# Reordering of the start-up phase: weight and step loads, PE warm-up, first x-products, bias spreading and the first Strassen operand sums

A Trainium2 kernel in Tile, reviewed for correctness before it was run.

## The reference

~~~python
import numpy as np
import jax
import jax.numpy as jnp
def _softmax(x, axis=-1):
    return jax.nn.softmax(x, axis=axis)
def _gelu(x):
    return jax.nn.gelu(x, approximate=True)
def _silu(x):
    return jax.nn.silu(x)
def _sigmoid(x):
    return jax.nn.sigmoid(x)
def _layernorm(x, axis=-1, eps=1e-05):
    m = jnp.mean(x, axis=axis, keepdims=True)
    v = jnp.var(x, axis=axis, keepdims=True)
    return (x - m) / jnp.sqrt(v + eps)
def _scatter_add(tgt, idx, src, axis=0):
    return tgt.at[idx].add(src)
def _segment_sum(src, seg, n):
    return jax.ops.segment_sum(src, seg, n)
kernel_name = 'mk_cond_resid_d1_seqx_r2_fb1bed'
def setup_inputs(seed: int=0):
    np.random.seed(seed)
    _w = jnp.asarray
    def _rec_inputs():
        import jax
        import jax.numpy as jnp
        _rk = jax.random.key(seed)
        x = -0.000125 + 0.9999 * jax.random.normal(jax.random.fold_in(_rk, 1), (64, 128, 512), jnp.float32)
        _lenS = 128 - jax.random.randint(jax.random.fold_in(_rk, 7), (64,), 0, max(1, 128 // 4) + 1, jnp.int32)
        _lenS2 = 128 - jax.random.randint(jax.random.fold_in(_rk, 8), (64,), 0, max(1, 128 // 4) + 1, jnp.int32)
        cond_1024 = -0.00493535 + 1.00056 * jax.random.normal(jax.random.fold_in(_rk, 11), (64, 512), jnp.float32)
        return (x, cond_1024)
    x, cond_1024 = _rec_inputs()
    def _L0_cond_setup():
        import jax, jax.numpy as jnp
        import numpy as np
        INPUT_DIM = 512
        HIDDEN_DIM = 512
        CHUNK_SIZE = 4
        def _linear_params(key, fan_in, fan_out):
            kw, kb = jax.random.split(key)
            bound = 1.0 / np.sqrt(fan_in)
            W = jax.random.uniform(kw, (fan_in, fan_out), jnp.float32, -bound, bound)
            b = jax.random.uniform(kb, (fan_out,), jnp.float32, -bound, bound)
            return (W, b)
        def _gru_forward(x, h0, Wz, bz, Wr, br, Wh, bh, Wp, bp):
            B, T, D = x.shape
            t = jnp.arange(T)
            do_prop = ((t + 1) % CHUNK_SIZE == 0) & (t < T - 1)
            xs = jnp.transpose(x, (1, 0, 2))
            def step(h, inp):
                x_t, prop = inp
                comb = jnp.concatenate([x_t, h], axis=-1)
                z = jax.nn.sigmoid(comb @ Wz + bz)
                r = jax.nn.sigmoid(comb @ Wr + br)
                comb2 = jnp.concatenate([x_t, r * h], axis=-1)
                h_cand = jnp.tanh(comb2 @ Wh + bh)
                h_new = (1.0 - z) * h + z * h_cand
                h_next = jnp.where(prop, jnp.tanh(h_new @ Wp + bp), h_new)
                return (h_next, h_new)
            _, ys = jax.lax.scan(step, h0, (xs, do_prop))
            return jnp.transpose(ys, (1, 0, 2))
        key = jax.random.key(seed)
        ks = jax.random.split(key, 6)
        x = jax.random.normal(ks[0], (64, 256, INPUT_DIM), jnp.float32)
        h0 = jax.random.normal(ks[1], (64, HIDDEN_DIM), jnp.float32)
        Wz, bz = _linear_params(ks[2], INPUT_DIM + HIDDEN_DIM, HIDDEN_DIM)
        Wr, br = _linear_params(ks[3], INPUT_DIM + HIDDEN_DIM, HIDDEN_DIM)
        Wh, bh = _linear_params(ks[4], INPUT_DIM + HIDDEN_DIM, HIDDEN_DIM)
        Wp, bp = _linear_params(ks[5], HIDDEN_DIM, HIDDEN_DIM)
        return {'x': x, 'h0': h0, 'Wz': Wz, 'bz': bz, 'Wr': Wr, 'br': br, 'Wh': Wh, 'bh': bh, 'Wp': Wp, 'bp': bp}
    _L0_cond_all = _L0_cond_setup()
    _L0_cond_in = {k: v for k, v in _L0_cond_all.items() if k in ('Wz', 'bz', 'Wr', 'br', 'Wh', 'bh', 'Wp', 'bp')}
    del _L0_cond_all
    return {'x': x, 'cond_1024': cond_1024, 'L0_cond_Wz': _L0_cond_in['Wz'], 'L0_cond_bz': _L0_cond_in['bz'], 'L0_cond_Wr': _L0_cond_in['Wr'], 'L0_cond_br': _L0_cond_in['br'], 'L0_cond_Wh': _L0_cond_in['Wh'], 'L0_cond_bh': _L0_cond_in['bh'], 'L0_cond_Wp': _L0_cond_in['Wp'], 'L0_cond_bp': _L0_cond_in['bp']}
def reference(x, cond_1024, L0_cond_Wz, L0_cond_bz, L0_cond_Wr, L0_cond_br, L0_cond_Wh, L0_cond_bh, L0_cond_Wp, L0_cond_bp):
    import jax
    import jax.numpy as jnp
    def _L0_cond_ref(x, h0, Wz, bz, Wr, br, Wh, bh, Wp, bp):
        import jax, jax.numpy as jnp
        import numpy as np
        INPUT_DIM = 512
        HIDDEN_DIM = 512
        CHUNK_SIZE = 4
        def _linear_params(key, fan_in, fan_out):
            kw, kb = jax.random.split(key)
            bound = 1.0 / np.sqrt(fan_in)
            W = jax.random.uniform(kw, (fan_in, fan_out), jnp.float32, -bound, bound)
            b = jax.random.uniform(kb, (fan_out,), jnp.float32, -bound, bound)
            return (W, b)
        def _gru_forward(x, h0, Wz, bz, Wr, br, Wh, bh, Wp, bp):
            B, T, D = x.shape
            t = jnp.arange(T)
            do_prop = ((t + 1) % CHUNK_SIZE == 0) & (t < T - 1)
            xs = jnp.transpose(x, (1, 0, 2))
            def step(h, inp):
                x_t, prop = inp
                comb = jnp.concatenate([x_t, h], axis=-1)
                z = jax.nn.sigmoid(comb @ Wz + bz)
                r = jax.nn.sigmoid(comb @ Wr + br)
                comb2 = jnp.concatenate([x_t, r * h], axis=-1)
                h_cand = jnp.tanh(comb2 @ Wh + bh)
                h_new = (1.0 - z) * h + z * h_cand
                h_next = jnp.where(prop, jnp.tanh(h_new @ Wp + bp), h_new)
                return (h_next, h_new)
            _, ys = jax.lax.scan(step, h0, (xs, do_prop))
            return jnp.transpose(ys, (1, 0, 2))
        return _gru_forward(x, h0, Wz, bz, Wr, br, Wh, bh, Wp, bp)
    x = x + _L0_cond_ref(x, cond_1024, L0_cond_Wz, L0_cond_bz, L0_cond_Wr, L0_cond_br, L0_cond_Wh, L0_cond_bh, L0_cond_Wp, L0_cond_bp)
    return x
_drawn_inputs = setup_inputs
def setup_inputs(seed=0):
    import zlib
    import numpy as np
    out = dict(_drawn_inputs(seed))
    spreads = {}
    factors = {'L0_cond_bz': 28.431,
     'L0_cond_Wr': 23.515,
     'L0_cond_br': 64.0,
     'L0_cond_bh': 4.394,
     'L0_cond_bp': 7.723}
    for name, (base, spread) in spreads.items():
        noise = np.random.default_rng([zlib.crc32(name.encode()), seed]).standard_normal(out[name].shape)
        drawn = base * np.exp(spread * noise) if base else spread * noise
        out[name] = jnp.asarray(drawn.astype(out[name].dtype))
    for name, factor in factors.items():
        out[name] = (out[name] * factor).astype(out[name].dtype)
    return out
~~~

## The kernel before

This version passed the check below.

~~~python
from contextlib import ExitStack
import concourse.bass as bass
import concourse.tile as tile
from concourse import mybir
from concourse.bass import ts
from concourse.masks import make_identity
from concourse._compat import with_exitstack
F32 = mybir.dt.float32
BF16 = mybir.dt.bfloat16
U16 = mybir.dt.uint16
AF = mybir.ActivationFunctionType
ALU = mybir.AluOpType
PSUM = bass.MemoryType.PSUM
@with_exitstack
def kernel_body(
    ctx: ExitStack,
    tc: tile.TileContext,
    x: bass.AP,
    h0: bass.AP,
    Wz: bass.AP,
    bz: bass.AP,
    Wr: bass.AP,
    br: bass.AP,
    Wh: bass.AP,
    bh: bass.AP,
    Wp: bass.AP,
    bp: bass.AP,
    out: bass.AP,
):
    nc = tc.nc
    B, T, D = x.shape
    H = h0.shape[1]
    P = 128
    S = 2
    V = B // S
    NQ = P // V
    J = H // NQ
    C = 2
    K = D // P
    Q4 = 4
    CHUNK = 4
    FIRST = 2
    LAST = T // Q4 - 1
    R, Z, H_ = range(3)
    assert V * NQ == P and D == H and J == P and T % 8 == 0
    const = ctx.enter_context(tc.tile_pool(name="const", bufs=1))
    xrp = ctx.enter_context(tc.tile_pool(name="xr", bufs=2))
    one = ctx.enter_context(tc.tile_pool(name="one", bufs=1))
    xtp = ctx.enter_context(tc.tile_pool(name="xt", bufs=2))
    mbp = ctx.enter_context(tc.tile_pool(name="mb", bufs=3))
    two = ctx.enter_context(tc.tile_pool(name="two", bufs=2))
    ps_c = ctx.enter_context(tc.tile_pool(name="ps_c", bufs=1, space=PSUM))
    ctx.enter_context(tc.manual_schedule())
    zeros = one.tile([P, 4 * J], BF16, tag="cq", name="zeros")
    nc.vector.memset(zeros, 0.0)
    ones = const.tile([1, V], F32, name="ones")
    nc.gpsimd.memset(ones, 1.0)
    wx = const.tile([P, K, 3, H], F32, name="wx")
    wh = [const.tile([P, K, H], F32, name=f"wh_{i}") for i in range(3)]
    wp = const.tile([P, K, H], F32, name="wp")
    tw_all = const.tile([P, 3, S * NQ * 3 * J // 2], F32, name="tw")
    tw = {
        n: tw_all[:, n - 2].rearrange("p (a q g u) -> p a q g u", a=S, q=NQ, g=3) for n in (2, 3, 4)
    }
    d5 = const.tile([P, S, NQ, 3, J // 2], F32, name="d5")
    din = const.tile([P, 3, NQ, 3, J // 4], F32, name="din")
    tt = const.tile([P, 7, 3, NQ, 3, J // 4], F32, name="tt")
    gates_in = (Wr, Wz, Wh)
    bias_row = tt.rearrange("p a b c d e -> p (a b c d e)")[0:1, : 3 * H].rearrange(
        "p (i n) -> p i n", i=3
    )
    def part(q):
        return slice(q * V, (q + 1) * V)
    def load_x(tile_, t0, n, j=0, engs=(nc.sync, nc.sync)):
        for h in range(S):
            for q in (0, 2, 1, 3):
                engs[q // 2].dma_start(
                    out=tile_[part(q), j : j + n, h, :], in_=x[ts(h, V), t0 : t0 + n, ts(q, J)]
                )
    def load_w(wt, w, k0=0, k1=K, engs=(nc.sync, nc.sync)):
        for q in (0, 2, 1, 3):
            engs[q // 2].dma_start(
                out=wt[part(q), k0:k1, :],
                in_=w[q * P + k0 * V : q * P + k1 * V, :].rearrange("(k e) n -> e k n", e=V),
            )
    both_queues = (nc.sync, nc.scalar)
    xr = {}
    def new_xr(g):
        xr[g] = xrp.tile([P, Q4, S, J], F32, tag="xr", name=f"xr_{g}")
    def load_step(t, engs=both_queues):
        for q in (0, 2, 1, 3):
            engs[q // 2].dma_start(
                out=xr[0][part(q), t], in_=x[:, t, ts(q, J)].rearrange("(h b) u -> b h u", h=S)
            )
    def load_wx(i, k0, k1):
        nc.sync.dma_start(
            out=wx[:, k0:k1, i, :],
            in_=gates_in[i][:D].rearrange("(p k) n -> p k n", k=K)[:, k0:k1],
        )
    h_init = two.tile([P, S, J], F32, tag="h", name="h_init")
    bias_x = const.tile([P, C, S, 3, J // 2], F32, name="bias_x")
    bias_p = const.tile([P, S, J], F32, name="bias_p")
    new_xr(0)
    load_step(0)
    load_wx(R, 0, 1)
    load_wx(R, 1, 2)
    load_step(1, (nc.scalar, nc.scalar))
    for i, b in enumerate((br, bh, bz)):
        nc.gpsimd.dma_start(out=bias_row[:, i, :], in_=b.rearrange("(o n) -> o n", o=1))
    load_wx(R, 2, K)
    dummy = const.tile([1, 1], F32, name="dummy")
    nc.scalar.activation(dummy, ones[:, 0:1], AF.Sigmoid)
    for i in (Z, H_):
        load_wx(i, 0, K)
    load_step(2, (nc.scalar, nc.scalar))
    held = const.tile([1, 1], F32, name="held")
    nc.gpsimd.tensor_copy(held, wx[0:1, 2, R, 0:1])
    for h in range(S):
        nc.gpsimd.dma_start(
            out=h_init[:, h, :],
            in_=h0[ts(h, V), :].rearrange("b (q j) -> q b j", q=NQ),
        )
    def load_wh(i):
        load_w(wh[i], gates_in[i][D:], engs=both_queues)
    xs = {}
    def load_xs(g):
        if g * Q4 < T:
            xs[g] = one.tile([P, Q4, S, J], F32, tag=f"xs{g % 2}", name=f"xs_{g}")
            load_x(xs[g], g * Q4, Q4)
    def later_loads():
        new_xr(1)
        load_x(xr[1], Q4, Q4)
        load_xs(2)
        load_w(wp, Wp)
        for q in range(NQ):
            nc.sync.dma_start(
                out=bias_p[part(q)],
                in_=bp.rearrange("(o d c j) -> c o d j", o=1, d=2, c=2)[q % 2].broadcast_to(
                    [V, S, J]
                ),
            )
    P_ = 3
    rec = [ps_c.tile([P, 2, 2, J], F32, name=f"rec_{n}") for n in ("0", "1", "z")]
    z = rec[2][:, 1]
    def gate_ps(i, h):
        return rec[2][:, 0] if i == Z else rec[h][:, 0 if i == R else 1]
    scratch = [ps_c.tile([P, 4 * J], F32, name=f"scratch_{n}") for n in "qraxy"]
    q_ps, r_ps, a_ps, *x_two = (
        s[:, : 3 * J].rearrange("p (m h v) -> p m h v", m=2, h=S) for s in scratch
    )
    q_bank, r_bank, a_bank, *x_banks = range(5)
    r_ = scratch[r_bank][:, 3 * J :]
    def quarters(v):
        return v.rearrange("p n (d c j) -> p c n d j", d=2, c=2)
    def spread(bank, rows, which):
        bank = bank.rearrange("p (i d j) -> p i d j", i=2, d=2)
        for h in range(S):
            for c in range(2):
                nc.tensor.matmul(
                    bank[part(2 * h + c), 0 : len(which)],
                    lhsT=ones,
                    rhs=quarters(bias_row[:, rows])[:, c],
                    start=True,
                    stop=True,
                )
        for j, i in enumerate(which):
            nc.scalar.copy(
                bias_x[:, :, :, i, :].rearrange("p n d u -> p d n u"),
                bank[:, j].rearrange("p d (n u) -> p d n u", n=C),
            )
    bias0 = bias_x[:, 0]
    bias_d = const.tile([P, S, 3, J // 2], F32, name="bias_d")
    def idle(n):
        for i in range(n):
            nc.tensor.matmul(
                rec[i // NQ % 3].rearrange("p a d n -> p (a d n)")[part(i % NQ)],
                lhsT=zeros[:, :V],
                rhs=zeros,
                start=True,
                stop=True,
            )
    def products(ps, h, left, rhs, start=False):
        for c in range(2):
            nc.tensor.matmul(
                ps[part(2 * h + c)],
                lhsT=left,
                rhs=rhs(c),
                start=start,
                stop=True,
                skip_group_check=True,
            )
    def gate(i, h, lT, w):
        for k in range(K):
            products(gate_ps(i, h), h, lT[:, h, ts(k, V)], lambda c: quarters(w)[:, c, k])
            yield S * J
    def product(ps, h, lT, w, k, start=False):
        c0, s0 = divmod(k, C)
        products(
            ps.rearrange("p (d j) -> p d j", d=2),
            h,
            lT[:, c0, s0 * B + h * V : s0 * B + (h + 1) * V],
            lambda c: quarters(w)[:, c, k],
            start,
        )
    def crossed(dst, h, i, func):
        for d in range(2):
            nc.scalar.activation(dst[ts(d, 2 * V)], gate_ps(i, h)[ts(h, 2 * V), d, :], func)
    def turn(dst, src):
        nc.vector.transpose(out=dst, in_=src)
    def new_T(tag, name):
        return two.tile([P, S, P], F32, tag=tag, name=name)
    xT = {}
    def join_x(g, i):
        if g * Q4 >= T:
            return
        if g not in xT:
            xT[g] = xtp.tile([P, Q4, C, P], F32, tag="xT", name=f"xT_{g}")
        src = xr[g] if g < FIRST else xs[g]
        nc.vector.transpose(
            out=xT[g][:, i].rearrange("p c (a h b) -> p h (c a) b", a=S, h=S),
            in_=src[:, i].rearrange("p h (e k) -> p h k e", k=K),
        )
    def outer(kb, nb, ka):
        return wx[:, kb * S + ka, :, :].rearrange("p g (q n u) -> p n q g u", q=NQ, n=C)[:, nb]
    OPERAND = {
        1: lambda ka: outer(0, 0, ka),
        2: lambda ka: outer(1, 0, ka),
        3: lambda ka: outer(1, 1, ka),
        4: lambda ka: tw[4][:, ka],
        5: lambda ka: d5[:, ka],
        6: lambda ka: tw[2][:, ka],
        7: lambda ka: tw[3][:, ka],
    }
    def inner(i, ka, na):
        return OPERAND[i](ka)[:, :, :, ts(na, J // 4)]
    def leftover(i):
        return din[:, i - 1] if i <= 3 else inner(i, 0, 1)
    def factor(i, j):
        return {
            1: lambda: inner(i, 0, 0),
            2: lambda: inner(i, 1, 0),
            3: lambda: inner(i, 1, 1),
            4: lambda: tt[:, i - 1, 2],
            5: lambda: leftover(i),
            6: lambda: tt[:, i - 1, 0],
            7: lambda: tt[:, i - 1, 1],
        }[j]()
    def sum_outer(n):
        for ka in range(S):
            if n == 3:
                nc.gpsimd.tensor_sub(tw[3][:, ka], outer(1, 1, ka), outer(0, 1, ka))
            elif n == 2:
                nc.gpsimd.tensor_add(tw[2][:, ka], tw[3][:, ka], outer(0, 0, ka))
            else:
                nc.gpsimd.tensor_sub(tw[4][:, ka], outer(1, 0, ka), tw[2][:, ka])
    def sum_outer_1(eng):
        for ka in range(S):
            eng.tensor_sub(d5[:, ka], outer(0, 1, ka), outer(0, 0, ka))
    def sum_inner(i, eng, gates=slice(0, 3)):
        def of(v):
            return v[:, :, gates]
        t = [of(tt[:, i - 1, n]) for n in range(3)]
        v = {ab: of(inner(i, *ab)) for ab in ((0, 0), (0, 1), (1, 0), (1, 1))}
        eng.tensor_sub(t[1], v[1, 1], v[0, 1])
        eng.tensor_add(t[0], t[1], v[0, 0])
        eng.tensor_sub(t[2], v[1, 0], t[0])
        eng.tensor_sub(of(leftover(i)), v[0, 1], v[0, 0])
    sx = {}
    def four(dst, top, low):
        half = B
        left, right = (lambda v: v[..., :half]), (lambda v: v[..., half:])
        nc.gpsimd.tensor_add(dst[0], left(low), right(low))
        nc.gpsimd.tensor_sub(dst[1], dst[0], left(top))
        nc.gpsimd.tensor_sub(dst[2], left(top), left(low))
        nc.gpsimd.tensor_sub(dst[3], right(top), dst[1])
    def sum_raw12(g):
        v = xT[g]
        sx[g, 12] = one.tile([P, 4, C, B], F32, tag="s12r", name=f"s12r_{g}")
        four([sx[g, 12][:, n] for n in range(4)], v[:, 0], v[:, 1])
    def sum_raw34(g):
        v = xT[g]
        sx[g, 34] = one.tile([P, 4, C, B], F32, tag="s73", name=f"s34r_{g}")
        four([sx[g, 34][:, n] for n in range(4)], v[:, 2], v[:, 3])
    def sum_raw4(g):
        v = xT[g]
        sx[g, 4] = one.tile([P, 4, B], F32, tag="s4r", name=f"s4r_{g}")
        four([sx[g, 4][:, n] for n in range(4)], v[:, 2, 1], v[:, 3, 1])
    def sum_s12(g):
        v = xT[g]
        o = sx[g, "o12"] = one.tile([P, 2, 2, P], F32, tag="o12", name=f"o12_{g}")
        nc.gpsimd.tensor_add(o[:, 0], v[:, 2:4, 0, :], v[:, 2:4, 1, :])
        nc.gpsimd.tensor_sub(o[:, 1], o[:, 0], v[:, 0:2, 0, :])
        s = sx[g, 56] = one.tile([P, 4, 2, B], F32, tag="s56", name=f"s56_{g}")
        four([s[:, n] for n in range(4)], o[:, :, 0], o[:, :, 1])
    def sum_s34(g):
        v = xT[g]
        o = sx[g, "o34"] = one.tile([P, 2, 2, P], F32, tag="o34", name=f"o34_{g}")
        nc.gpsimd.tensor_sub(o[:, 0], v[:, 0:2, 0, :], v[:, 2:4, 0, :])
        nc.gpsimd.tensor_sub(o[:, 1], v[:, 0:2, 1, :], sx[g, "o12"][:, 1])
        s = sx[g, 73] = one.tile([P, 4, 2, B], F32, tag="s73", name=f"s73_{g}")
        four([s[:, n] for n in range(4)], o[:, :, 0], o[:, :, 1])
    def lhs(g, i, j):
        if i in (1, 2):
            rows, s = (xT[g][:, 0, i - 1], xT[g][:, 1, i - 1]), lambda n: sx[g, 12][:, n, i - 1]
        elif i in (8, 9):
            rows, s = (xT[g][:, 2, i - 8], xT[g][:, 3, i - 8]), lambda n: sx[g, 34][:, n, i - 8]
        elif i == 4:
            rows, s = (xT[g][:, 2, 1], xT[g][:, 3, 1]), lambda n: sx[g, 4][:, n]
        else:
            key, tab, n0 = {
                5: ("o12", 56, 0), 6: ("o12", 56, 1), 7: ("o34", 73, 0), 3: ("o34", 73, 1)
            }[i]
            o = sx[g, key][:, n0]
            rows, s = (o[:, 0], o[:, 1]), lambda n: sx[g, tab][:, n, n0]
        if j in (1, 2):
            return rows[0][:, ts(j - 1, B)]
        if j == 4:
            return rows[1][:, ts(1, B)]
        return s({5: 0, 6: 1, 7: 2, 3: 3}[j])
    cp = {}
    G = {}
    def new_cp(q):
        if q not in cp:
            cp[q] = one.tile([P, C, 2, S, 3, J // 2], F32, tag=f"cp{q % 2}", name=f"cp_{q}")
            for b in range(2):
                G[2 * q + b] = cp[q][:, :, b]
    def seed(i, t, h):
        if t < T:
            rows = slice(None) if i == Z else ts(h, 2 * V)
            nc.scalar.copy(
                gate_ps(i, h)[rows].rearrange("p d (c n) -> p d c n", c=C),
                G[t][rows, :, :, i, :].rearrange("p c d n -> p d c n"),
            )
    queue = []
    place = [0, 0]
    reader = {}
    def put(units):
        for unit, cols, bank, end, read in units:
            queue.append((unit, cols, reader.get(bank, -1), end))
            for b in read:
                reader[b] = len(queue) - 1
    def fill(n, h):
        for _ in range(n):
            if place[h] == len(queue):
                return
            unit, cols, after, end = queue[place[h]]
            while h == 0 and after >= place[1]:
                yield 0
            unit(h)
            yield cols
            place[h] += 1
            if h == 1 and end is not None:
                end()
    def banks(t):
        first, second = scratch[:2] if t % 2 == 0 else scratch[2:4]
        return (first[:, : S * J], first[:, S * J :], second[:, : S * J])
    def add_bias(t, gates):
        new_cp(t // 2)
        for i in gates:
            nc.vector.tensor_add(
                G[t][:, :, :, i, :],
                banks(t)[i].rearrange("p (h c n) -> p c h n", h=S, c=C),
                bias_x[:, :, :, i, :],
            )
    def plain_unit(t, e, k, start, end=None, gates=()):
        g, i = divmod(t, Q4)
        bank = (q_bank, q_bank, r_bank) if t % 2 == 0 else (a_bank, a_bank, x_banks[0])
        return (
            lambda h: product(banks(t)[e], h, xT[g][:, i], wx[:, :, e, :], k, start and e != Z),
            S * J,
            bank[e],
            end,
            {bank[e] for e in gates},
        )
    def plain(t, gates=(R, Z, H_)):
        order = [(e, k) for e in gates for k in range(K)]
        if t == Q4 - 1:
            order = [(e, k) for k in range(K) for e in gates]
        return [
            plain_unit(
                t,
                e,
                k,
                k == 0,
                *((lambda: add_bias(t, gates), gates) if t > 1 and (e, k) == order[-1] else ()),
            )
            for e, k in order
        ]
    MB = {}
    TERMS = {8: ((8, 1),), 9: ((9, 2),), 10: ((1, 5), (2, 3)), 11: ((8, 5), (9, 3))}
    def terms(i):
        return TERMS.get(i, ((i, i),))
    def batch(n, ms):
        def runs(ps):
            return ps.rearrange("p m h (g u) -> p m (h g) u", g=3)
        def unit(h, ps, m, j, e, start):
            g, i = ms[m]
            x_, w_ = terms(i)[e]
            right = factor(w_, j)
            products(
                ps[:, m].rearrange("p d (g u) -> p d g u", g=3),
                h,
                lhs(g, x_, j)[:, ts(h, V)],
                lambda c: right[:, c::2],
                start and m == 0 and e == 0,
            )
        def units(ps, j, start):
            return [
                lambda h, m=m, e=e: unit(h, ps, m, j, e, start)
                for m, (_, i) in enumerate(ms)
                for e in range(len(terms(i)))
            ]
        nm = len(ms)
        what = f"{ms[0][0]}_{ms[0][1]}"
        def blocks(b, a):
            return MB[what][:, :nm, b].rearrange("p m h g (a u) -> p m a (h g) u", a=2)[:, :, a]
        def copied(tag, name, ps):
            c = one.tile([P, 2, S, 3 * J // 4], F32, tag=tag, name=f"{name}_{what}")
            nc.scalar.copy(c[:, :nm], ps[:, :nm])
            return c
        x_ps, x_bank = x_two[len(T2) % 2], x_banks[len(T2) % 2]
        T2[what] = q1 = q2 = None
        def end_x():
            MB[what] = mbp.tile([P, 2, 2, S, 3, J // 2], F32, tag="mb", name=f"mb_{what}")
            for m, (g, i) in enumerate(ms):
                M[g, i] = MB[what][:, m]
            T2[what] = copied("cx", "cx", x_ps)
        def end_q():
            nonlocal q1
            q1 = copied("cq", "cq", q_ps)
        def end_r():
            nc.vector.tensor_add(T2[what][:, :nm], r_ps[:, :nm], T2[what][:, :nm])
            nc.vector.tensor_add(blocks(0, 0), runs(a_ps[:, :nm]), runs(q1[:, :nm]))
        def end_q2():
            nonlocal q2
            q2 = copied("cq", "cq2", q_ps)
            nc.vector.tensor_add(blocks(1, 1), runs(q_ps[:, :nm]), runs(T2[what][:, :nm]))
        def end_r2():
            nc.vector.tensor_add(blocks(0, 1), runs(r_ps[:, :nm]), runs(q2[:, :nm]))
            nc.vector.tensor_add(blocks(1, 0), runs(x_ps[:, :nm]), runs(q2[:, :nm]))
        seq = []
        for ps, bank, j, start, end, read in (
            (a_ps, a_bank, 2, True, None, ()),
            (x_ps, x_bank, 7, True, end_x, (x_bank,)),
            (q_ps, q_bank, 1, True, end_q, (q_bank,)),
            (r_ps, r_bank, 5, True, end_r, (r_bank, a_bank)),
            (x_ps, x_bank, 4, False, None, ()),
            (q_ps, q_bank, 6, False, end_q2, (q_bank,)),
            (r_ps, r_bank, 3, False, end_r2, (r_bank, x_bank)),
        ):
            us = units(ps, j, start)
            seq += [(u, 3 * J // 2, bank, None, ()) for u in us[:-1]]
            seq.append((us[-1], 3 * J // 2, bank, end, read))
        return seq
    M = {}
    T2 = {}
    def batches(g):
        if g * Q4 >= T:
            return []
        ms = [(g, i) for i in (1, 2, 6, 5, 7, 3, 4)]
        if g + 1 < LAST:
            ms += [(g + 1, i) for i in (1, 6, 2, 5, 3, 7, 4)]
        else:
            ms.pop()
        return sum((batch((g, n), ms[2 * n : 2 * n + 2]) for n in range(7) if 2 * n < len(ms)), [])
    def flat(v):
        return v.rearrange("p b h g u -> p (b h g u)")
    def add(dst, a, b):
        nc.gpsimd.tensor_add(dst, a, b)
    def with_bias(g, i, v):
        m = M[g, i].rearrange("p b d g u -> p b (d g u)")
        v = v.rearrange("p d g u -> p (d g u)")
        nc.gpsimd.tensor_add(m, m, v.unsqueeze(1).to_broadcast([P, 2, 3 * J]))
    def c_block(g, a, nb):
        new_cp(2 * g + a)
        return flat(cp[2 * g + a][:, nb])
    def m_(g, i):
        return flat(M[g, i])
    def outer_1(g):
        with_bias(g, 1, bias0)
    def outer_c11(g):
        add(c_block(g, 0, 0), m_(g, 1), m_(g, 2))
    def outer_u1(g):
        add(m_(g, 6), m_(g, 6), m_(g, 1))
    def outer_5(g):
        with_bias(g, 5, bias_d)
        add(c_block(g, 0, 1), m_(g, 6), m_(g, 5))
    def outer_c12(g):
        add(c_block(g, 0, 1), c_block(g, 0, 1), m_(g, 3))
    def outer_u2(g):
        add(m_(g, 7), m_(g, 7), m_(g, 6))
    def outer_c22(g):
        add(c_block(g, 1, 1), m_(g, 7), m_(g, 5))
    def outer_c21(g):
        add(c_block(g, 1, 0), m_(g, 7), m_(g, 4))
    def pair_left(a, p1, p2, g=1):
        with_bias(g, p2, bias0)
        add(c_block(g, a, 0), m_(g, p1), m_(g, p2))
    def pair_right(a, p1, x_, g=1):
        with_bias(g, x_, bias_x[:, 1])
        add(c_block(g, a, 1), m_(g, p1), m_(g, x_))
    PLACES = (
        (1, 7, 6), (1, 7, 0), (6, 8, 0), (6, 8, 0), (1, 8, 5), (1, 7, 0), (6, 8, 0), (6, 6, 0),
    )
    HEAD = {0: (4, 6, 0), 1: (8, 6, 0), 2: (16, 12, 0), 3: (8, 6, 8), 4: (6, 8, 0)}
    TAIL = {
        T - 10: (5, 9, 0), T - 9: (1, 7, 5), T - 8: (1, 7, 0), T - 7: (1, 5, 0), T - 6: (0, 5, 0),
        T - 5: (0, 4, 3), T - 4: (0, 5, 0), T - 3: (0, 4, 0), T - 2: (0, 4, 0), T - 1: (0, 0, 0),
    }
    def both(n):
        for _ in range(n):
            for h in range(S):
                for _ in fill(1, h):
                    pass
    def now(units):
        put(units)
        both(len(units))
    first = {i: [plain(t, (i,)) for t in range(2)] for i in (R, Z, H_)}
    idle(36)
    spread(scratch[3], slice(0, 2), (R, H_))
    spread(scratch[1], slice(2, 3), (Z,))
    join_x(0, 0)
    now(first[R][0])
    join_x(0, 1)
    nc.gpsimd.tensor_sub(bias_d, bias_x[:, 1], bias0)
    load_wh(R)
    now(first[R][1])
    for t in range(2):
        add_bias(t, (R,))
    for h in range(S):
        seed(R, 0, h)
    load_step(3, (nc.scalar, nc.scalar))
    now(sum(first[Z], []))
    for i in (1, 2):
        sum_inner(i, nc.vector, slice(0, 2))
    for t in range(2):
        add_bias(t, (Z,))
    seed(Z, 0, 0)
    hT = new_T("hT", "hT_init")
    for h in range(S):
        turn(hT[:, h, :], h_init[:, h, :])
    load_wh(Z)
    join_x(0, 2)
    for i in (1, 2):
        sum_inner(i, nc.vector, slice(2, 3))
    now(sum(first[H_], []))
    for t in range(2):
        add_bias(t, (H_,))
    join_x(0, 3)
    sum_outer_1(nc.vector)
    nc.gpsimd.tensor_copy(held, d5[0:1, 1, 0, 0, 0:1])
    for i in (3, 5):
        sum_inner(i, nc.gpsimd)
    sum_outer(3)
    load_wh(H_)
    later_loads()
    put(plain(2, (R, Z)) + plain(3) + plain(2, (H_,)))
    both(6)
    state = {0: (h_init, hT)}
    made = {}
    def shared(t, name, new):
        if (t, name) not in made:
            made[t, name] = new()
        return made[t, name]
    def new_two(name, t):
        return shared(t, name, lambda: two.tile([P, S, J], F32, tag=name, name=f"{name}_{t}"))
    def new_turned(tag, name, t):
        return shared(t, name, lambda: new_T(tag, f"{name}_{t}"))
    def begin(t):
        u = (t - 3) % 8
        even = FIRST + 2 * ((t - 3) // 8)
        if t == 1:
            put(batch((1, 0), [(1, 1), (1, 2)]))
        elif t == 2:
            put(batch((1, 1), [(1, 10), (1, 11)]) + batch((1, 2), [(1, 8), (1, 9)]))
        elif t == 3:
            put(batches(FIRST))
        elif u == 7:
            put(batches(even + 2))
        if t == T - 10:
            put(
                batch((LAST, 0), [(LAST - 1, 4), (LAST, 1)])
                + batch((LAST, 1), [(LAST, 2), (LAST, 10)])
                + plain(T - 1, (R,))[:2]
                + plain(T - 2)
                + plain(T - 1, (R,))[2:]
                + plain(T - 1, (H_,))
                + plain(T - 1, (Z,))
            )
    def behind_r(t, duo, u):
        odd = FIRST + 2 * duo + 1
        if t == 2:
            pair_left(0, 1, 2)
            sum_inner(7, nc.gpsimd)
        elif t == 3:
            pair_right(0, 1, 10)
        if t == 4:
            sum_inner(4, nc.gpsimd)
        if u == 0 and duo >= 1 and odd - 2 < LAST:
            outer_u2(odd - 2)
    def join(t, duo, u, n):
        even, odd = FIRST + 2 * duo, FIRST + 2 * duo + 1
        if t == 1:
            join_x(1, 2 + n)
        elif t == 2:
            join_x(2, n)
        elif t == 4:
            join_x(3, 2 * n)
            join_x(3, 2 * n + 1)
        elif n == 0:
            if duo >= 0 and u in (5, 6):
                join_x(even + 2, u - 5)
            elif duo >= 0 and u == 7:
                join_x(even + 2, 2)
                join_x(even + 2, 3)
            elif duo >= 1 and u == 1:
                join_x(odd, 0)
                join_x(odd, 1)
            elif duo >= 1 and u in (2, 3):
                join_x(odd, u)
    def behind_step(t, duo, u, h_new):
        g, j = divmod(t, Q4)
        even, odd = FIRST + 2 * duo, FIRST + 2 * duo + 1
        if t == T - 7:
            pair_left(0, 1, 2, LAST)
            pair_right(0, 1, 10, LAST)
        if t == 0:
            sum_outer(2)
            sum_outer(4)
        if t == 3:
            pair_left(1, 8, 9)
            pair_right(1, 8, 11)
        if duo >= 0:
            if u == 0 and duo >= 1 and odd - 2 < LAST:
                outer_c22(odd - 2)
                outer_c21(odd - 2)
            if even * Q4 < T:
                if u == 0:
                    sum_s34(even)
                elif u == 1:
                    outer_1(even)
                    outer_c11(even)
                    sum_raw12(odd)
                elif u == 2:
                    outer_u1(even)
                    outer_5(even)
                    sum_raw4(even)
                elif u == 3:
                    outer_c12(even)
                    outer_u2(even)
                    outer_c22(even)
                    if odd < LAST:
                        sum_s12(odd)
                elif u == 4:
                    if odd < LAST:
                        sum_s34(odd)
                    outer_c21(even)
                    if odd < LAST:
                        outer_1(odd)
                elif u == 5 and odd < LAST:
                    sum_raw4(odd)
                elif u == 6 and odd < LAST:
                    outer_u1(odd)
                    outer_c11(odd)
                elif u == 7 and odd < LAST:
                    outer_5(odd)
                    outer_c12(odd)
        if duo >= -1 and (even + 2) * Q4 < T:
            if t == 2 or (u == 6 and duo >= 0):
                sum_raw12(even + 2)
            if u == 7:
                sum_s12(even + 2)
        if t < T - 1:
            nc.gpsimd.tensor_add(xr[g][:, j], xr[g][:, j], h_new)
        n = 0
        if t >= T - CHUNK:
            n = 3 if t == T - 2 else 0
        elif j == Q4 - 1:
            n = 4
        if n:
            for h in range(S):
                for q in range(NQ):
                    nc.sync.dma_start(
                        out=out[ts(h, V), t - n + 1 : t + 1, ts(q, J)],
                        in_=xr[g][part(q), j - n + 1 : j + 1, h, :],
                    )
        if j == 1 and g >= 1 and (g + 1) * Q4 < T:
            new_xr(g + 1)
            load_x(xr[g + 1], (g + 1) * Q4, Q4)
        if t in (1, 2):
            load_xs(t + 2)
        if duo >= 0:
            if u == 3:
                load_xs(odd + 2)
            elif u == 7:
                load_xs(even + 4)
    def half(h):
        for t in range(T):
            g, j = divmod(t, Q4)
            prop = j == CHUNK - 1 and t < T - 1
            last = t == T - 1
            duo, u = divmod(t - 3, 8)
            places = HEAD.get(t) or TAIL.get(t) or PLACES[u]
            if h == 0:
                begin(t)
            h_old, hT = state[t]
            yield from gate(R, h, hT, wh[R])
            if h == 1:
                behind_r(t, duo, u)
            rh, rhT = new_two("rh", t), new_turned("rhT", "rhT", t)
            crossed(r_, h, R, AF.Sigmoid)
            nc.vector.tensor_mul(rh[:, h, :], r_, h_old[:, h, :])
            turn(rhT[:, h, :], rh[:, h, :])
            if t not in (3, T - 5):
                seed(R, t + 1, h)
            if last or t == 0:
                seed(H_, t, h)
            if h == 1:
                join(t, duo, u, 0)
            if t == 0:
                yield from fill(2 * K, h)
            yield from gate(Z, h, hT, wh[Z])
            keep = new_two("keep", t)
            if h == 1:
                for i in range(S):
                    crossed(z[:, i, :], i, Z, AF.Sigmoid)
                nc.vector.scalar_tensor_tensor(
                    out=keep, in0=z, scalar=1.0, in1=h_old, op0=ALU.subtract, op1=ALU.mult
                )
                join(t, duo, u, 1)
                if t == 1:
                    sum_raw34(1)
                    sum_inner(6, nc.gpsimd)
                if last:
                    nc.gpsimd.tensor_sub(xr[g][:, j], xr[g][:, j], keep)
                if t == 0:
                    join_x(1, 0)
                    join_x(1, 1)
                    sum_raw12(1)
                if t == 2:
                    for n in range(2, 4):
                        join_x(2, n)
            yield from fill(places[0], h)
            yield from gate(H_, h, rhT, wh[H_])
            h_new = new_two("h", t)
            cand = new_two("c", t)
            crossed(cand[:, h, :], h, H_, AF.Tanh)
            c = z[:, h, :]
            nc.vector.tensor_mul(c, cand[:, h, :], c)
            if last:
                o = xr[g][:, j, h, :]
                nc.vector.tensor_add(o, c, o)
                (nc.sync, nc.scalar)[h].dma_start(
                    out=out[ts(h, V), t, :].rearrange("b (q n) -> q b n", q=NQ), in_=o
                )
                return
            hT = new_turned("hT", "hT", t)
            nc.vector.tensor_sub(h_new[:, h, :], c, keep[:, h, :])
            turn(hT[:, h, :], h_new[:, h, :])
            if prop:
                nc.scalar.copy(gate_ps(P_, h)[ts(h, 2 * V)], bias_p[ts(h, 2 * V)])
            elif t < T - 2:
                seed(H_, t + 1, h)
            if h == 1 and t != T - 2:
                seed(Z, t + 1, 0)
            state[t + 1] = h_new, hT
            yield from fill(places[1], h)
            if h == 1 and t == T - 2:
                seed(Z, t + 1, 0)
            if prop:
                yield from gate(P_, h, hT, wp)
                h_next = new_two("hprop", t)
                hT = new_turned("hT", "hpT", t)
                crossed(h_next[:, h, :], h, P_, AF.Tanh)
                turn(hT[:, h, :], h_next[:, h, :])
                if t in (3, T - 5):
                    seed(R, t + 1, h)
                seed(H_, t + 1, h)
                state[t + 1] = h_next, hT
                yield from fill(places[2], h)
            if h == 1:
                behind_step(t, duo, u, h_new)
    LAG = 700
    halves = [half(0), half(1)]
    at = [0, LAG]
    live = [True, True]
    while any(live):
        h = 0 if live[0] and (not live[1] or at[0] <= at[1]) else 1
        cost = next(halves[h], None)
        if cost is None:
            live[h] = False
        elif cost == 0:
            at[1] += next(halves[1], 0)
        else:
            at[h] += cost
_INS = [
    "x",
    "cond_1024",
    "L0_cond_Wz",
    "L0_cond_bz",
    "L0_cond_Wr",
    "L0_cond_br",
    "L0_cond_Wh",
    "L0_cond_bh",
    "L0_cond_Wp",
    "L0_cond_bp",
]
_OUTS = [((64, 128, 512), "float32")]
def kernel(**inputs):
    import numpy as _np
    import concourse.bacc as _bacc
    import concourse.tile as _tile
    from concourse import mybir as _mybir
    from concourse.bass_utils import run_bass_kernel_spmd as _run
    nc = _bacc.Bacc("TRN2", target_bir_lowering=False, num_devices=1)
    arrays, args = {}, []
    for name in _INS:
        a = _np.ascontiguousarray(inputs[name])
        arrays[f"in_{name}_dram"] = a
        args.append(nc.dram_tensor(f"in_{name}_dram", a.shape, _mybir.dt.from_np(a.dtype), kind="ExternalInput").ap())
    for i, (shape, dtype) in enumerate(_OUTS):
        dt = _mybir.dt.from_np(_np.dtype(dtype))
        args.append(nc.dram_tensor(f"out_{i}_dram", shape, dt, kind="ExternalOutput").ap())
    with _tile.TileContext(nc) as tc:
        kernel_body(tc, *args)
    r = _run(nc, [arrays], core_ids=[0])
    got = tuple(r.results[0][f"out_{i}_dram"] for i in range(len(_OUTS)))
    return got[0]
~~~

## The change

The change shortens the start of the recurrent kernel. It merges the first two R weight loads, moves the step-2 load to the sync queue, and starts the R and Z x-products straight after a slightly longer PE warm-up instead of behind the bias broadcasts. The biases are spread over the partitions later, R and H first and Z just before it is added, using scratch banks that are still idle. The operand sums for products 1 and 2 move earlier on VectorE, and the sums for product 7 move one step later on GpSimd.

~~~diff
--- before.py
+++ after.py
@@ -101,19 +101,18 @@
     bias_x = const.tile([P, C, S, 3, J // 2], F32, name="bias_x")
     bias_p = const.tile([P, S, J], F32, name="bias_p")
     new_xr(0)
     load_step(0)
-    load_wx(R, 0, 1)
-    load_wx(R, 1, 2)
+    load_wx(R, 0, 2)
     load_step(1, (nc.scalar, nc.scalar))
     for i, b in enumerate((br, bh, bz)):
         nc.gpsimd.dma_start(out=bias_row[:, i, :], in_=b.rearrange("(o n) -> o n", o=1))
     load_wx(R, 2, K)
     dummy = const.tile([1, 1], F32, name="dummy")
     nc.scalar.activation(dummy, ones[:, 0:1], AF.Sigmoid)
     for i in (Z, H_):
         load_wx(i, 0, K)
-    load_step(2, (nc.scalar, nc.scalar))
+    load_step(2, (nc.sync, nc.sync))
     held = const.tile([1, 1], F32, name="held")
     nc.gpsimd.tensor_copy(held, wx[0:1, 2, R, 0:1])
     for h in range(S):
         nc.gpsimd.dma_start(
@@ -515,25 +514,26 @@
     def now(units):
         put(units)
         both(len(units))
     first = {i: [plain(t, (i,)) for t in range(2)] for i in (R, Z, H_)}
-    idle(36)
-    spread(scratch[3], slice(0, 2), (R, H_))
-    spread(scratch[1], slice(2, 3), (Z,))
+    idle(48)
     join_x(0, 0)
     now(first[R][0])
     join_x(0, 1)
+    now(first[R][1])
+    now(first[Z][0])
+    for i in (1, 2):
+        sum_inner(i, nc.vector, slice(0, 2))
+    spread(scratch[3], slice(0, 2), (R, H_))
     nc.gpsimd.tensor_sub(bias_d, bias_x[:, 1], bias0)
     load_wh(R)
-    now(first[R][1])
+    now(first[Z][1])
     for t in range(2):
         add_bias(t, (R,))
     for h in range(S):
         seed(R, 0, h)
+    spread(scratch[4], slice(2, 3), (Z,))
     load_step(3, (nc.scalar, nc.scalar))
-    now(sum(first[Z], []))
-    for i in (1, 2):
-        sum_inner(i, nc.vector, slice(0, 2))
     for t in range(2):
         add_bias(t, (Z,))
     seed(Z, 0, 0)
     hT = new_T("hT", "hT_init")
@@ -590,11 +590,11 @@
     def behind_r(t, duo, u):
         odd = FIRST + 2 * duo + 1
         if t == 2:
             pair_left(0, 1, 2)
-            sum_inner(7, nc.gpsimd)
         elif t == 3:
             pair_right(0, 1, 10)
+            sum_inner(7, nc.gpsimd)
         if t == 4:
             sum_inner(4, nc.gpsimd)
         if u == 0 and duo >= 1 and odd - 2 < LAST:
             outer_u2(odd - 2)
~~~

## The check

The check is the build for the chip, then a run in the instruction-level simulator with its race detector on. The run must end, and the outputs must be finite and agree with the reference within bounds. The ways it can end:

A. it passes
B. a data race: two accesses to the same memory (SBUF, PSUM or DRAM) that nothing orders, a PSUM bank conflict among them
C. a semaphore race: a wait that different increments can meet, or an increment or clear that is not ordered with a wait and can change what the wait sees
D. deadlock or hang: instructions wait on each other for ever, whether the build finds the cycle, the simulator stops, or the run times out
E. NaN or inf turns up in an output or on the way
F. wrong values: finite, but they differ from the reference by more than the check allows
G. a read of memory that was never written or still holds another tile's data, or an access out of bounds
H. the build refuses the kernel: no space, an operand or instruction that the hardware rules do not allow, or a check of the builder such as low-precision accumulation
I. the chip stops the program with an error

## The review, before the run

The least trusted place is the new order around `spread`, `sum_inner` and `bias_d`. Tile orders accesses as the code states them, so a wrong statement order is kept faithfully.

**1. `bias_d` reads a part of `bias_x` that nothing has written.**
- `bias_x` is `[P, C, S, 3, J // 2]`. `spread(scratch[3], slice(0, 2), (R, H_))` fills only gate indices 0 and 2.
- The next statement is `nc.gpsimd.tensor_sub(bias_d, bias_x[:, 1], bias0)`. It reads all three gates of both halves.
- Gate Z is written only by `spread(scratch[4], slice(2, 3), (Z,))`, after `now(first[Z][1])`, the R `add_bias` calls and the R seeds. The old code ran both spreads before the subtraction.
- `bias_x` is the only tile of its tag in the `const` pool, which is opened first, so no earlier tile lent it bytes. The Z part is never-written memory, which the simulator fills with NaN.
- 2 × 64 of the 384 values per partition of `bias_d` become NaN. The later Z spread is a write after this read and is ordered behind it, so it cannot repair anything.
- `outer_5` adds `bias_d` through `with_bias(g, 5, bias_d)`, first at t = 5 (u = 2). From there NaN goes into `cp`, `seed(Z, ...)`, the sigmoid, the state and the output. A per-instruction check would stop at the subtraction itself.

**2. `bias_row` is overwritten before it is read.**
- It is a view of partition 0 of `tt`, floats 0 to 1535. Each `tt[:, i-1, n]` holds 4·3·32 = 384 floats, so the view covers `tt[:, 0, 0..2]` (0–1151) and `tt[:, 1, 0]` (1152–1535).
- `sum_inner(1)` and `sum_inner(2)` with `slice(0, 2)` write 64 of every 96 floats there. 1024 of the 1536 bias values are lost.
- Both spreads now follow these sums, so br, bh and bz all arrive corrupted. The old code called `sum_inner` after both spreads.
- Tile makes the spread matmuls wait for VectorE, so this is no race. The values are finite but wrong, and large: br is scaled by 64 and Wr by 23.5. Alone it would fail the comparison.

**Checked and found safe**
- Z products: `start and e != Z` leaves the Z columns' written-bits clear after R's k = 0 start in the same bank. R[0] precedes Z[0] in q, and R[1] precedes Z[1] in a. Z therefore overwrites first and then adds.
- Spread banks: `scratch[3]` and `scratch[4]` are unused at that moment. H of t = 1 writes `scratch[3]` later with a start, after the ScalarE copies.
- `idle(48)`: twelve rounds over four quadrants and three `rec` banks; every group is closed before the seeds.
- `load_wx(R, 0, 2)` covers the same bytes as the two loads it replaces, and `load_step(2)` only changes queue.
- `sum_inner(7)` at t = 3: 18 queued units drain in t = 0 and 14 in t = 1. At t = 2, 28 of 42 drain, leaving 14. Step 3 runs those 14 plus 8 of `batches(FIRST)`, and step 4 runs 14 more. Product 7 is in the third batch (units 28 and up), reached at t = 5, so its operands exist in time.
- Waits: PE waits for VectorE (`sum_inner`), which waits for DMAs; ScalarE waits for PE; GpSimd waits for ScalarE. There is no cycle, and slot counts are unchanged.
- Bank collisions and semaphores: all generated by Tile, with no manual counts.

The only doubt is how the failure shows: as NaN produced at `bias_d`, or as a reported read of unwritten bytes. The wrong biases would show only in the final comparison, so they come later.

A 2%, B 1%, C 1%, D 2%, E 50%, F 11%, G 31%, H 1%, I 1%.

Forecast: E.

## The result

The version read memory that it had not written, or went out of bounds.

~~~text
RuntimeError: Attempt to read data for sbuf tensor bias_x_92 (id: 18) accessed memory that's partially uninitialized
~~~

## The repair

A later version passed the same check. Against the failing version:

~~~diff
--- before.py
+++ after.py
@@ -66,9 +66,7 @@
     din = const.tile([P, 3, NQ, 3, J // 4], F32, name="din")
     tt = const.tile([P, 7, 3, NQ, 3, J // 4], F32, name="tt")
     gates_in = (Wr, Wz, Wh)
-    bias_row = tt.rearrange("p a b c d e -> p (a b c d e)")[0:1, : 3 * H].rearrange(
-        "p (i n) -> p i n", i=3
-    )
+    bias_row = tw_all.rearrange("p a b -> p (a b)")[0:1, : 3 * H].rearrange("p (i n) -> p i n", i=3)
     def part(q):
         return slice(q * V, (q + 1) * V)
     def load_x(tile_, t0, n, j=0, engs=(nc.sync, nc.sync)):
@@ -111,7 +109,8 @@
     nc.scalar.activation(dummy, ones[:, 0:1], AF.Sigmoid)
     for i in (Z, H_):
         load_wx(i, 0, K)
-    load_step(2, (nc.sync, nc.sync))
+    for t in (2, 3):
+        load_step(t, (nc.sync, nc.sync))
     held = const.tile([1, 1], F32, name="held")
     nc.gpsimd.tensor_copy(held, wx[0:1, 2, R, 0:1])
     for h in range(S):
@@ -524,7 +523,6 @@
     for i in (1, 2):
         sum_inner(i, nc.vector, slice(0, 2))
     spread(scratch[3], slice(0, 2), (R, H_))
-    nc.gpsimd.tensor_sub(bias_d, bias_x[:, 1], bias0)
     load_wh(R)
     now(first[Z][1])
     for t in range(2):
@@ -532,15 +530,16 @@
     for h in range(S):
         seed(R, 0, h)
     spread(scratch[4], slice(2, 3), (Z,))
-    load_step(3, (nc.scalar, nc.scalar))
+    nc.gpsimd.tensor_sub(bias_d, bias_x[:, 1], bias0)
+    load_wh(Z)
     for t in range(2):
         add_bias(t, (Z,))
     seed(Z, 0, 0)
+    load_wh(H_)
+    join_x(0, 2)
     hT = new_T("hT", "hT_init")
     for h in range(S):
         turn(hT[:, h, :], h_init[:, h, :])
-    load_wh(Z)
-    join_x(0, 2)
     for i in (1, 2):
         sum_inner(i, nc.vector, slice(2, 3))
     now(sum(first[H_], []))
@@ -552,7 +551,6 @@
     for i in (3, 5):
         sum_inner(i, nc.gpsimd)
     sum_outer(3)
-    load_wh(H_)
     later_loads()
     put(plain(2, (R, Z)) + plain(3) + plain(2, (H_,)))
     both(6)
~~~

## Which parts matter

Each of these was run through the same check:

- the repair without its part at lines 542 to 555 (from `load_wh(Z)`) of the failing version: passed the check
- only the part of the repair at lines 527 to 527 (from `nc.gpsimd.tensor_sub(bias_d, bias_x[:, 1], bias0)`) of the failing version: was refused by the build ("  line 823, in kernel: with _tile.TileContext(nc) as tc:")
- only the part of the repair at lines 542 to 555 (from `load_wh(Z)`) of the failing version: was refused by the build ("  line 821, in kernel: with _tile.TileContext(nc) as tc:")
- the repair without its part at lines 69 to 71 (from `bias_row = tt.rearrange("p a b c d e -> p (a b c d e)")[0:1, : 3 * H].`) of the failing version: gave wrong values ("output 0 (64, 128, 512): relative error 2.509e-01 (under 2e-2 is asked for); farthest at (28, 0, 55): -2.110537052154541 for -0.4851793050765991")
- the repair without its part at lines 114 to 114 (from `load_step(2, (nc.sync, nc.sync))`) of the failing version: read memory that it had not written, or went out of bounds ("RuntimeError: Attempt to read data for sbuf tensor xr_0_94 (id: 20) accessed memory that's uninitialized")
- the repair without its part at lines 535 to 535 (from `load_step(3, (nc.scalar, nc.scalar))`) of the failing version: was refused by the build ("  line 821, in kernel: with _tile.TileContext(nc) as tc:")

## Why

**The fault that stops the run.** `bias_x` is `[P, C, S, 3, J // 2]`, and its only writers are the `nc.scalar.copy` calls in `spread`, one gate per entry of `which`. The failing version runs these in this order:

1. `spread(scratch[3], slice(0, 2), (R, H_))` writes gates 0 and 2.
2. `nc.gpsimd.tensor_sub(bias_d, bias_x[:, 1], bias0)` reads gates 0, 1 and 2 of both halves.
3. `spread(scratch[4], slice(2, 3), (Z,))` writes gate 1.

At step 2 one third of each operand has never been written. Of the 3 × 128 values per partition in each operand, the 128 of gate Z are missing. That matches "bias_x_92 … partially uninitialized". The other early readers are the `add_bias(t, (R,))` calls, and they read only gate 0. The later Z copy writes bytes that the subtraction reads, so it is ordered after the read and cannot help. The earlier kernel ran both spreads before the subtraction.

**A second fault behind it.** `bias_row` lay on partition 0 of `tt`, floats 0 to 1535. `sum_inner` for products 1 and 2, with `slice(0, 2)`, writes 64 of every 96 floats there, or 1024 of the 1536. The change moved those sums ahead of both spreads, so most bias values are overwritten before they are read. The run stopped before this could show.

**What the repair does.** Two moves in it cure real faults.

- The subtraction is deleted at line 527 and put back after the Z spread by the part at line 535. It then reads three written gates. This is a cure: the repaired kernel agrees with the reference.
- `bias_row` moves to `tw_all`, floats 0 to 1535, which is exactly `tw[2]` (2·4·3·64 = 1536). Its first other writer is `sum_outer(2)` at the end of step 0, after both spreads. The repair without this part gave a relative error of 2.509e-01, farthest at step 0. That proves the second fault.

**What has nothing to do with it.** The repair without lines 542 to 555 passed, so deleting the old `load_wh(Z)`, `join_x(0, 2)` and `load_wh(H_)` is not needed. The listing does not say whether the lines inserted before `hT` belong to that part.

The loop `for t in (2, 3)` matters only inside the repair. The part at line 535 removes `load_step(3, (nc.scalar, nc.scalar))`. Without the loop nobody loads step 3, and the check reports `xr_0_94` uninitialized. The failing version did load step 3, so this is not one of its faults.

**The refused builds.** They fit the loss of an only writer.

- Line 527 alone leaves `bias_d` unwritten.
- Lines 542 to 555 alone remove `load_wh(Z)`, and `load_wh(H_)` too if its insertion is a separate part.
- The repair without line 535 leaves both `bias_d` and `wh[Z]` unwritten.

The printed text names only the line of the `TileContext`, so the reason is read from the code.

**Not settled.** The smallest repair, moving the subtraction below the Z spread and moving `bias_row`, was not run on its own. Moving only the subtraction was not run either. The 2.509e-01 run suggests it would end in wrong values.

## On a chip

Yes, by the code: the Z part of `bias_d` would be computed from whatever bytes `bias_x` held before, because the Z copy is ordered after the read, and `outer_5` adds that to the gates. The overwritten `bias_row` would give wrong biases as well; the run with a relative error of 2.509e-01 shows that in the simulator, and nothing shown was run on a chip.

## The review in hindsight

The review named the cause but chose another letter. Its first point quotes the exact statement, notes that the first spread fills "only gate indices 0 and 2", and sets the Z spread after the read. The deciding step was to compare the gates in `which` with the full slice `bias_x[:, 1]`.

The choice of letter went wrong in giving more weight to the NaN that would spread from `bias_d` than to the read that makes it. The review itself wrote "A per-instruction check would stop at the subtraction itself", and that is what happened. The read comes before any instruction has computed a NaN, so a checker that looks for unwritten bytes at reads speaks before one that looks at computed results. The code alone does not say whether such a checker is there.

Its second point, that the bias row is overwritten by `sum_inner`, was confirmed by the run of the repair without the new `bias_row`. So was its verdict that this alone "would fail the comparison". Its safe lines on `load_step(2)`, the Z products, the spread banks and `sum_inner(7)` are not contradicted by any run: the repaired kernel keeps those pieces and passes.

## What to carry to other kernels

When start-up work is reordered, list for each statement in the reordered stretch, moved or not, the whole slice it reads and find the writer of every part above it (here the moved statement was the writer, and the reader stayed in place); a tensor filled gate by gate is not ready after its first fill. Look also for buffers that borrow another tensor's bytes: moving the owner's writes earlier can overwrite the borrowed data before it is read, and program-order dependencies then preserve the wrong order faithfully. After the first reported fault, keep looking, because here a second one lay behind it.
